# Moving the next half's first layer norm one expert step earlier, with its own PSUM banks and a new place for its statistics

A Trainium2 kernel in raw Bass, reviewed for correctness before it was run.

## The reference

~~~python
import numpy as np
import jax
import jax.numpy as jnp
def _softmax(x, axis=-1):
    return jax.nn.softmax(x, axis=axis)
def _gelu(x):
    return jax.nn.gelu(x, approximate=True)
def _silu(x):
    return jax.nn.silu(x)
def _sigmoid(x):
    return jax.nn.sigmoid(x)
def _layernorm(x, axis=-1, eps=1e-05):
    m = jnp.mean(x, axis=axis, keepdims=True)
    v = jnp.var(x, axis=axis, keepdims=True)
    return (x - m) / jnp.sqrt(v + eps)
def _scatter_add(tgt, idx, src, axis=0):
    return tgt.at[idx].add(src)
def _segment_sum(src, seg, n):
    return jax.ops.segment_sum(src, seg, n)
kernel_name = 'mk_vit_tower_d1_tok_img2048_r4_d8a93a'
def setup_inputs(seed: int=0):
    np.random.seed(seed)
    _w = jnp.asarray
    def _rec_inputs():
        import jax
        import jax.numpy as jnp
        _rk = jax.random.key(seed)
        x = -0.0043416 + 0.998921 * jax.random.normal(jax.random.fold_in(_rk, 1), (64, 64, 64, 2), jnp.float32)
        return x
    x = _rec_inputs()
    def _L0_tok_setup():
        import jax, jax.numpy as jnp
        import numpy as np
        H, N, CH = (64, 64, 1)
        def _r2c(x):
            return x[..., 0] + 1j * x[..., 1]
        def _bilinear(dt, Ac, Bc):
            n = Ac.shape[-1]
            I = jnp.eye(n, dtype=Ac.dtype)
            half = (dt.astype(Ac.real.dtype) / 2)[:, None]
            A_back = I - half * Ac
            A_fwd = I + half * Ac
            dB = dt.astype(Ac.dtype) * jnp.linalg.solve(A_back, Bc[..., None])[..., 0]
            dA = jnp.linalg.solve(A_back, A_fwd)
            return (dA, dB)
        def _krylov(L, dA, dB):
            x = dB[..., None]
            A_ = dA
            while x.shape[-1] < L:
                x = jnp.concatenate([x, jnp.einsum('hnm,hml->hnl', A_, x)], axis=-1)
                A_ = A_ @ A_
            return x[..., :L]
        key = jax.random.key(seed)
        kA, kB, kC, kdt = jax.random.split(key, 4)
        M = jax.random.normal(kA, (H, N, N, 2), dtype=jnp.float32) / np.float32(np.sqrt(N))
        Mc = _r2c(M)
        Ac = 0.5 * (Mc - jnp.conjugate(jnp.swapaxes(Mc, -1, -2))) - 0.5 * jnp.eye(N, dtype=Mc.dtype)
        A = jnp.stack([Ac.real, Ac.imag], axis=-1)
        B = jax.random.normal(kB, (H, N, 2), dtype=jnp.float32)
        C = jax.random.normal(kC, (CH, H, N, 2), dtype=jnp.float32)
        log_dt = jax.random.uniform(kdt, (H, 1), dtype=jnp.float32, minval=np.float32(np.log(0.001)), maxval=np.float32(np.log(0.1)))
        return {'A': A, 'B': B, 'C': C, 'log_dt': log_dt, 'L': 512}
    _L0_tok_all = _L0_tok_setup()
    _L0_tok_in = {k: v for k, v in _L0_tok_all.items() if k in ('A', 'B', 'log_dt')}
    del _L0_tok_all
    def _L0_attn_setup():
        import jax, jax.numpy as jnp
        import numpy as np
        B, T, C = (4, 512, 512)
        N_HEAD = 16
        QK_HD = 128
        VO_HD = 128
        W_STD = 0.02
        key = jax.random.key(seed)
        ks = jax.random.split(key, 5)
        x = jax.random.normal(ks[0], (B, T, C), dtype=jnp.float32)
        Wq = jax.random.normal(ks[1], (N_HEAD * QK_HD, C), dtype=jnp.float32) * W_STD
        Wk = jax.random.normal(ks[2], (N_HEAD * QK_HD, C), dtype=jnp.float32) * W_STD
        Wv = jax.random.normal(ks[3], (N_HEAD * VO_HD, C), dtype=jnp.float32) * W_STD
        Wo = jax.random.normal(ks[4], (C, N_HEAD * VO_HD), dtype=jnp.float32) * W_STD
        return {'x': x, 'Wq': Wq, 'Wk': Wk, 'Wv': Wv, 'Wo': Wo}
    _L0_attn_all = _L0_attn_setup()
    _L0_attn_in = {k: v for k, v in _L0_attn_all.items() if k in ('Wq', 'Wk', 'Wv', 'Wo')}
    del _L0_attn_all
    def _L0_ffn_setup():
        import jax, jax.numpy as jnp
        import numpy as np
        B, S, D = (4, 512, 512)
        E = 8
        N_SHARE = 2
        N_ROUTED = E - N_SHARE
        H = 2048 // E
        key = jax.random.key(seed)
        ks = jax.random.split(key, 12)
        s = 0.02
        return {'x': jax.random.normal(ks[0], (B, S, D), jnp.float32), 'Wg': jax.random.normal(ks[1], (D, E), jnp.float32) * s, 'bg': jnp.zeros((E,), jnp.float32), 'Wgate': jax.random.normal(ks[2], (N_ROUTED, D, H), jnp.float32) * s, 'bgate': jnp.zeros((N_ROUTED, H), jnp.float32), 'Wup': jax.random.normal(ks[3], (N_ROUTED, D, H), jnp.float32) * s, 'bup': jnp.zeros((N_ROUTED, H), jnp.float32), 'Wdown': jax.random.normal(ks[4], (N_ROUTED, H, D), jnp.float32) * s, 'bdown': jnp.zeros((N_ROUTED, D), jnp.float32), 'Ws_up': jax.random.normal(ks[5], (D, N_SHARE * H), jnp.float32) * s, 'bs_up': jnp.zeros((N_SHARE * H,), jnp.float32), 'Ws_down': jax.random.normal(ks[6], (N_SHARE * H, D), jnp.float32) * s, 'bs_down': jnp.zeros((D,), jnp.float32)}
    _L0_ffn_all = _L0_ffn_setup()
    _L0_ffn_in = {k: v for k, v in _L0_ffn_all.items() if k in ('Wg', 'bg', 'Wgate', 'bgate', 'Wup', 'bup', 'Wdown', 'bdown', 'Ws_up', 'bs_up', 'Ws_down', 'bs_down')}
    del _L0_ffn_all
    return {'x': x, 'L0_tok_A': _L0_tok_in['A'], 'L0_tok_B': _L0_tok_in['B'], 'L0_tok_log_dt': _L0_tok_in['log_dt'], 'L0_attn_Wq': _L0_attn_in['Wq'], 'L0_attn_Wk': _L0_attn_in['Wk'], 'L0_attn_Wv': _L0_attn_in['Wv'], 'L0_attn_Wo': _L0_attn_in['Wo'], 'L0_ffn_Wg': _L0_ffn_in['Wg'], 'L0_ffn_bg': _L0_ffn_in['bg'], 'L0_ffn_Wgate': _L0_ffn_in['Wgate'], 'L0_ffn_bgate': _L0_ffn_in['bgate'], 'L0_ffn_Wup': _L0_ffn_in['Wup'], 'L0_ffn_bup': _L0_ffn_in['bup'], 'L0_ffn_Wdown': _L0_ffn_in['Wdown'], 'L0_ffn_bdown': _L0_ffn_in['bdown'], 'L0_ffn_Ws_up': _L0_ffn_in['Ws_up'], 'L0_ffn_bs_up': _L0_ffn_in['bs_up'], 'L0_ffn_Ws_down': _L0_ffn_in['Ws_down'], 'L0_ffn_bs_down': _L0_ffn_in['bs_down']}
def reference(x, L0_tok_A, L0_tok_B, L0_tok_log_dt, L0_attn_Wq, L0_attn_Wk, L0_attn_Wv, L0_attn_Wo, L0_ffn_Wg, L0_ffn_bg, L0_ffn_Wgate, L0_ffn_bgate, L0_ffn_Wup, L0_ffn_bup, L0_ffn_Wdown, L0_ffn_bdown, L0_ffn_Ws_up, L0_ffn_bs_up, L0_ffn_Ws_down, L0_ffn_bs_down):
    import jax
    import jax.numpy as jnp
    def _L0_tok_ref(A, B, C, log_dt, L):
        import jax, jax.numpy as jnp
        import numpy as np
        H, N, CH = (64, 64, 1)
        def _r2c(x):
            return x[..., 0] + 1j * x[..., 1]
        def _bilinear(dt, Ac, Bc):
            n = Ac.shape[-1]
            I = jnp.eye(n, dtype=Ac.dtype)
            half = (dt.astype(Ac.real.dtype) / 2)[:, None]
            A_back = I - half * Ac
            A_fwd = I + half * Ac
            dB = dt.astype(Ac.dtype) * jnp.linalg.solve(A_back, Bc[..., None])[..., 0]
            dA = jnp.linalg.solve(A_back, A_fwd)
            return (dA, dB)
        def _krylov(L, dA, dB):
            x = dB[..., None]
            A_ = dA
            while x.shape[-1] < L:
                x = jnp.concatenate([x, jnp.einsum('hnm,hml->hnl', A_, x)], axis=-1)
                A_ = A_ @ A_
            return x[..., :L]
        Ac, Bc, Cc = (_r2c(A), _r2c(B), _r2c(C))
        dt = jnp.exp(log_dt)
        dA, dB = _bilinear(dt, Ac, Bc)
        x = _krylov(L, dA, dB)
        k = jnp.einsum('chn,hnl->chl', Cc, x).real.astype(jnp.float32)
        return k
    def _L0_attn_ref(x, Wq, Wk, Wv, Wo):
        import jax, jax.numpy as jnp
        import numpy as np
        B, T, C = (4, 512, 512)
        N_HEAD = 16
        QK_HD = 128
        VO_HD = 128
        W_STD = 0.02
        b, t, c = x.shape
        q = (x @ Wq.T).reshape(b, t, N_HEAD, QK_HD).transpose(0, 2, 1, 3)
        k = (x @ Wk.T).reshape(b, t, N_HEAD, QK_HD).transpose(0, 2, 1, 3)
        v = (x @ Wv.T).reshape(b, t, N_HEAD, VO_HD).transpose(0, 2, 1, 3)
        scale = 1.0 / jnp.sqrt(jnp.asarray(QK_HD, dtype=x.dtype))
        att = jnp.einsum('bhqd,bhkd->bhqk', q, k) * scale
        causal = jnp.tril(jnp.ones((t, t), dtype=bool))
        att = jnp.where(causal, att, jnp.asarray(-jnp.inf, dtype=att.dtype))
        att = jax.nn.softmax(att, axis=-1)
        y = jnp.einsum('bhqk,bhkd->bhqd', att, v)
        y = y.transpose(0, 2, 1, 3).reshape(b, t, N_HEAD * VO_HD)
        return y @ Wo.T
    def _L0_ffn_ref(x, Wg, bg, Wgate, bgate, Wup, bup, Wdown, bdown, Ws_up, bs_up, Ws_down, bs_down):
        import jax, jax.numpy as jnp
        import numpy as np
        B, S, D = (4, 512, 512)
        E = 8
        N_SHARE = 2
        N_ROUTED = E - N_SHARE
        H = 2048 // E
        b, s, d = x.shape
        T = b * s
        n = Wgate.shape[0]
        xf = x.reshape(T, d)
        gate = xf @ Wg + bg
        vals, ids = jax.lax.top_k(gate, n)
        rows = jnp.arange(T)[:, None]
        masked = jnp.full_like(gate, -jnp.inf).at[rows, ids].set(vals)
        probs = jax.nn.softmax(masked, axis=-1)
        routed_mask = (ids[:, :, None] == jnp.arange(n)).any(axis=1)
        w = probs[:, :n] * routed_mask
        g = jnp.einsum('td,ndh->tnh', xf, Wgate) + bgate
        u = jnp.einsum('td,ndh->tnh', xf, Wup) + bup
        h = jax.nn.silu(g) * u
        eo = jnp.einsum('tnh,nhd->tnd', h, Wdown) + bdown
        routed_out = jnp.einsum('tnd,tn->td', eo, w)
        share = jax.nn.silu(xf @ Ws_up + bs_up) @ Ws_down + bs_down
        return (routed_out + share).reshape(b, s, d)
    h = _L0_tok_ref(L0_tok_A, L0_tok_B, x, L0_tok_log_dt, 512)
    h = h + _L0_attn_ref(_layernorm(h, axis=-1), L0_attn_Wq, L0_attn_Wk, L0_attn_Wv, L0_attn_Wo)
    h = h + _L0_ffn_ref(_layernorm(h, axis=-1), L0_ffn_Wg, L0_ffn_bg, L0_ffn_Wgate, L0_ffn_bgate, L0_ffn_Wup, L0_ffn_bup, L0_ffn_Wdown, L0_ffn_bdown, L0_ffn_Ws_up, L0_ffn_bs_up, L0_ffn_Ws_down, L0_ffn_bs_down)
    return h
_drawn_inputs = setup_inputs
def setup_inputs(seed=0):
    import zlib
    import numpy as np
    out = dict(_drawn_inputs(seed))
    spreads = {'L0_ffn_bg': (0.0, 0.343),
     'L0_ffn_bgate': (0.0, 0.542),
     'L0_ffn_bup': (0.0, 0.553),
     'L0_ffn_bdown': (0.0, 0.1),
     'L0_ffn_bs_up': (0.0, 0.1),
     'L0_ffn_bs_down': (0.0, 0.1)}
    factors = {}
    for name, (base, spread) in spreads.items():
        noise = np.random.default_rng([zlib.crc32(name.encode()), seed]).standard_normal(out[name].shape)
        drawn = base * np.exp(spread * noise) if base else spread * noise
        out[name] = jnp.asarray(drawn.astype(out[name].dtype))
    for name, factor in factors.items():
        out[name] = (out[name] * factor).astype(out[name].dtype)
    return out
~~~

## The kernel before

This version passed the check below.

Parts that the change does not touch are left out, as marked.

~~~python
from contextlib import ExitStack
import numpy as np
import concourse.bass as bass
from concourse import mybir
f32 = mybir.dt.float32
f32r = mybir.dt.float32r
ALU = mybir.AluOpType
ACT = mybir.ActivationFunctionType
AX = mybir.AxisListType.X
P = 128
HD, NS, SEQ, CH = 64, 64, 512, 64
QH, GH = 16, 4
NQ, NG = HD // QH, QH // GH
INV = 10
DBL = 8
XC = 2 ** DBL
D, NHEAD, DH = 512, 16, 128
KC = D // P
TOK = CH * HD
HALVES = 2
TH = TOK // HALVES
TG = 512
NTG, TPG = TH // TG, TG // P
NT = TH // P
T = HD
NEXP, TOPK, HID = 8, 6, 256
NSH = 2
HC = HID // P
ITEMS = NHEAD + TOPK + NSH
SCALE = float(DH) ** -0.5
MASKED = -1e30
EPS = 1e-5
WCOLS = 2 * KC * HID + HC * D
ACOLS = 3 * KC * DH + D
SCOLS = KC * HID + HC * D
# ... lines 36 to 41 left out
def ssm_steps():
    G = range(NG)
# ... lines 44 to 68 left out
def ssm_program(nc, ins, hbuf, m, s):
    PE, DV, AC = ssm_steps()
    SR = m["zmat"]
    ET = m["zmat_t"]
# ... lines 73 to 77 left out
    def bank_b(g):
        return m["bank"][NG + g][:, :]
    def a4(g, cols):
        return bank_a(g)[:, 0:GH * cols].rearrange("p (h c) -> p h c", h=GH)
    def b4(g, cols):
        return bank_b(g)[:, 0:GH * cols].rearrange("p (h c) -> p h c", h=GH)
    def heads(q):
        return bass.ds(q * QH, QH)
    def half_dt(q, cols, count=QH, at=0):
        return m["hdt"][:, bass.ds(q * QH + at, count)].unsqueeze(2).to_broadcast([P, count, cols])
    def sync(e, after_first):
# ... lines 89 to 113 left out
    def vector(e):
# ... lines 115 to 123 left out
        with e.Fori(0, NQ) as q:
# ... lines 125 to 141 left out
            for g in range(NG):
                e.wait_ge(s["act"], AC.after(q, "G", g))
                v.tensor_reduce(m["rowsum"][:, grp(g)], SR[:, grp(g), 0:128], axis=AX, op=ALU.add,
                                apply_absolute_value=True).then_inc(s["dve"], 1)
            e.wait_ge(s["norm_ready"], q + 1)
            v.reciprocal(m["alpha"][:, :], m["norm"][:, :]).then_inc(s["link"], 1)
            e.wait_ge(s["link"], links * q + 4)
            for g in range(NG):
# ... lines 150 to 243 left out
    def gpsimd(e, beside_inverse):
        with e.Fori(0, NQ) as q:
# ... lines 246 to 249 left out
            beside_inverse(q)
    def tensor(e):
        mm = nc.tensor.matmul
        def s_and_third(h):
            return SR[:, h, :].rearrange("p (b c) -> p b c", b=3)[:, 0:3:2, :]
        with e.Fori(0, NQ) as q:
# ... lines 256 to 284 left out
            for g in range(NG):
                e.wait_ge(s["dve"], DV.after(q, "T", 0, g))
                for i in range(GH):
                    h = g * GH + i
                    last = mm(a4(g, 128)[:, i, :], ET[:, h, :], m["b_all"][:, bass.ds(q * QH + h, P)],
                              start=True, stop=True)
                last.then_inc(s["pe"], 1)
            for j in range(DBL):
                n = 2 ** j
                for g in range(NG):
                    e.wait_ge(s["dve"], DV.after(q, "b", g) if j == 0 else DV.after(q, "T", j, g))
                    for i in range(GH):
                        h = g * GH + i
                        if n <= 64:
                            last = mm(a4(g, 128)[:, i, :], ET[:, h, :], s_and_third(h), start=True, stop=True)
                        else:
                            mm(a4(g, 128)[:, i, :], ET[:, h, :], SR[:, h, 0:128], start=True, stop=True)
                            last = mm(b4(g, n)[:, i, :], ET[:, h, :], m["xk"][:, h, 0:n], start=True, stop=True)
                    last.then_inc(s["pe"], 1)
                if j < DBL - 1:
# ... lines 305 to 307 left out
            for g in range(NG):
                e.wait_ge(s["act"], AC.after(q, "X", DBL - 1, g))
                for i in range(GH):
                    h = g * GH + i
                    last = mm(a4(g, 128)[:, i, :], SR[:, h, 0:128], m["cy"][:, h, :], start=True, stop=True)
                last.then_inc(s["pe"], 1)
            for g in range(NG):
                e.wait_ge(s["act"], AC.after(q, "Y", g))
                for i in range(GH):
                    h = g * GH + i
                    bank = bank_a(g) if i < 2 else bank_b(g)
                    last = mm(bank[:, (i % 2) * XC:(i % 2 + 1) * XC], m["cy"][:, h, :], m["xk"][:, h, :],
                              start=True, stop=True)
                last.then_inc(s["pe"], 1)
    return dict(sync=sync, store=store, vector=vector, scalar=scalar, gpsimd=gpsimd, tensor=tensor)
def token_program(nc, ins, hbuf, wscr, out, m, s):
    HU, VU = NHEAD * NTG, (TOPK + NSH) * NTG
    BQ, BK, BV, BS, BT, BY, BO0, BO1 = (m["bank"][i][:, :] for i in range(8))
    BO = [BO0, BO1, BT, BY]
    BL = [BO0, BO1]
    BR = [BT, BY]
    BG, BU = [BQ, BV], [BK, BS]
    def tile_cols(t):
        return slice(t * P, (t + 1) * P)
    def group_cols(tg):
        return slice(tg * TG, (tg + 1) * TG)
    def pairs(bank):
        return bank.rearrange("p (i c) -> p i c", i=TPG)
    def w_proj(k, which):
        return slice((which * KC + k) * DH, (which * KC + k + 1) * DH)
    W_OUT = slice(3 * KC * DH, ACOLS)
    def w_hid(k, which, j):
        at = (which * KC + k) * HID + j * P
        return slice(at, at + P)
    def w_down(j, shared):
        at = (1 if shared else 2) * KC * HID + j * D
        return slice(at, at + D)
    def three(out_ap, hi, lo, rhi, rlo, start, stop):
        nc.tensor.matmul(out_ap, hi, rhi, start=start, stop=False)
        nc.tensor.matmul(out_ap, hi, rlo, start=False, stop=False)
        return nc.tensor.matmul(out_ap, lo, rhi, start=False, stop=stop)
    def split_hi(dst, src):
        return nc.scalar.activation(dst, src, ACT.Copy)
    def split_lo(dst, src, hi):
        return nc.vector.tensor_tensor(dst, src, hi.bitcast(f32), ALU.subtract)
    def pieces(cols):
        step = -(-cols // 3 // P) * P
        return [(a, min(a + step, cols)) for a in range(0, cols, step)]
    def item_hi(e, n, par, cols, k):
        a, b = pieces(cols)[k]
        e.wait_ge(s["raw_loaded"], 16 * (n + 1))
        e.wait_ge(s["o_done"], 16 * (n - 1) + 1)
        nc.scalar.activation(m["whi"][:, par, a:b], m["raw"][:, a:b], ACT.Copy).then_inc(s["w_hi"], 1)
    def item_lo(e, n, par, cols, bias, between=()):
        for k, (a, b) in enumerate(pieces(cols)):
            e.wait_ge(s["w_hi"], 3 * n + k + 1)
            last = nc.gpsimd.tensor_tensor(m["wlo"][:, par, a:b], m["raw"][:, a:b],
                                           m["whi"][:, par, a:b].bitcast(f32), ALU.subtract)
            if bias and k == 2:
                last = nc.gpsimd.tensor_copy(m["ebias"][:, par, 0:bias], m["raw"][:, cols:cols + bias])
            if k < len(between):
                between[k]()
        last.then_inc(s["w_ready"], 1)
    def norm_group(hf, phase, tg):
        return (hf * 2 + phase) * NTG + tg
    def dve_stats(e, hf, phase, tg):
        v, g = nc.vector, norm_group(hf, phase, tg)
        if phase == 0:
            e.wait_ge(s["acc_loaded"][tg], 16 * (hf + 1))
        else:
            e.wait_ge(s["o_added"], 4 * (hf * (HU + VU) + HU - NTG + tg + 1) + 4)
        for i in range(TPG):
            last = v.bn_stats(m["stats"][:, i, :], m["acc"][:, tg * TPG + i, :])
        last.then_inc(s["ln_stats"], 1)
        e.wait_ge(s["ln_stats"], g + 1)
        e.sem_inc(s["turn_dve"], 1)
        for i in range(TPG):
            last = v.bn_aggr(m["mean_var"][:, i, :], m["stats"][:, i, :])
        last.then_inc(s["ln_aggr"], 1)
    def dve_normalise(e, hf, phase, tg, i):
        g = norm_group(hf, phase, tg)
        if i == 0:
            e.wait_ge(s["ln_rstd"], g + 1)
            e.sem_inc(s["turn_dve"], 1)
        e.wait_ge(s["xn_turned"], g * TPG + i + 1)
        e.sem_inc(s["turn_dve"], 1)
        nc.vector.tensor_scalar(m["xn"][:, i % 2, :], m["acc"][:, tg * TPG + i, :], m["mean_var"][:, i, 0:1],
                                m["rstd"][:, i:i + 1], ALU.subtract, ALU.mult).then_inc(s["xn_ready"], 1)
    def dve_norm(e, hf, phase, tg, i):
        tile = norm_group(hf, phase, tg) * TPG + i
        e.wait_ge(s["x_hi"], tile + 1)
        cols = tile_cols(tg * TPG + i)
        split_lo(m["xlo"][:, :, cols], pairs(BL[i % 2]), m["xhi"][:, :, cols]).then_inc(s["x_split"], 1)
    def dve_norm_alone(e, hf, phase, tg):
        dve_normalise(e, hf, phase, tg, 0)
        if phase == 1:
            dve_gate(e, hf, tg - 1)
        for i in range(TPG):
            if i + 1 < TPG:
                dve_normalise(e, hf, phase, tg, i + 1)
            dve_norm(e, hf, phase, tg, i)
    def dve_gate(e, hf, tg):
        e.wait_ge(s["gate_turned"], hf * NTG + tg + 1)
        nc.vector.tensor_tensor(m["gate"][:, tg * TPG:(tg + 1) * TPG, :],
                                BO1[:, 0:TPG * NEXP].rearrange("p (t x) -> p t x", t=TPG),
                                m["bg"][:, :].unsqueeze(1).to_broadcast([P, TPG, NEXP]), ALU.add).then_inc(s["gate_read"], 1)
    def pool_norm(e, hf, phase, tg):
        p, g = nc.gpsimd, norm_group(hf, phase, tg)
        e.wait_ge(s["ln_aggr"], g + 1)
        e.sem_inc(s["turn_pool"], 1)
        p.tensor_scalar(m["var_eps"][:, :], m["mean_var"][:, :, 1], EPS, None, ALU.add).then_inc(s["ln_eps"], 1)
        e.wait_ge(s["ln_eps"], g + 1)
        p.tensor_tensor(m["rstd"][:, :], m["var_eps"][:, :], m["neg_half"][:, :], ALU.pow).then_inc(s["ln_rstd"], 1)
    def act_norm(e, hf, phase, tg, i):
        e.wait_ge(s["xn_turned"], norm_group(hf, phase, tg) * TPG + i + 3)
        split_hi(m["xhi"][:, :, tile_cols(tg * TPG + i)], pairs(BL[i % 2])).then_inc(s["x_hi"], 1)
    def pe_norm(e, hf, phase, tg, i):
        tile = norm_group(hf, phase, tg) * TPG + i
        e.wait_ge(s["xn_ready"], tile + 1)
        e.wait_ge(s["x_split"], tile + 1)
        for k in range(KC):
            last = nc.tensor.transpose(pairs(BL[i % 2])[:, k, :], m["xn"][:, i % 2, tile_cols(k)], m["ident"][:, :])
        last.then_inc(s["xn_turned"], 1)
    def pe_gate(e, hf, tg):
        e.wait_ge(s["x_split"], (norm_group(hf, 1, tg) + 1) * TPG + 2)
        for k in range(KC):
            last = three(BO0[0:NEXP, :], m["wg_hi"][:, k, :], m["wg_lo"][:, k, :], m["xhi"][:, k, group_cols(tg)],
                         m["xlo"][:, k, group_cols(tg)], k == 0, k == KC - 1)
        last.then_inc(s["gate_done"], 1)
    def act_gate(e, hf, tg):
        e.wait_ge(s["gate_done"], hf * NTG + tg + 1)
        nc.scalar.activation(m["gate_t"][0:NEXP, :], BO0[0:NEXP, :], ACT.Copy).then_inc(s["gate_copied"], 1)
    def pe_turn_gate(e, hf, tg):
        e.wait_ge(s["gate_copied"], hf * NTG + tg + 1)
        e.sem_inc(s["turn_pe"], 1)
        for i in range(TPG):
            last = nc.tensor.transpose(BO1[:, i * NEXP:(i + 1) * NEXP], m["gate_t"][0:NEXP, tile_cols(i)],
                                       m["ident"][0:NEXP, 0:NEXP])
        last.then_inc(s["gate_turned"], 1)
    def norms_beside(step):
        inside = {("start", 0): (0, 1), ("first", 0): (0, 2), ("first", 1): (0, 3)}
        inside.update({("last", 5 + tg): (1, tg) for tg in range(3)})
        after = {("start", 0): (0, 2), ("first", 0): (0, 3)}
        after.update({("last", 4 + tg): (1, tg) for tg in range(NTG)})
        return inside.get(step), after.get(step)
    def pe_project(e, which, bank, free, done, u, n, hf, tg, par):
        if which == 1:
            e.wait_ge(s["w_ready"], n + 1)
            e.wait_ge(s["x_split"], hf * 2 * NT + (tg + 1) * TPG + 2)
        e.wait_ge(free, u + 1)
        for k in range(KC):
            w = w_proj(k, which)
            last = three(bank, m["whi"][:, par, w], m["wlo"][:, par, w], m["xhi"][:, k, group_cols(tg)],
                         m["xlo"][:, k, group_cols(tg)], k == 0, k == KC - 1)
        last.then_inc(done, 1)
    def pe_scores(e, u):
# ... lines 464 to 466 left out
        for i in range(TPG):
            c = tile_cols(i)
            last = nc.tensor.matmul(BS[:, c], m["qt"][:, c], m["kt"][:, c], start=True, stop=True)
        last.then_inc(s["s_done"], 1)
    def pe_turn_v(e, u):
# ... lines 472 to 475 left out
    def pe_turn_p(e, u, w):
        e.wait_ge(s["p_ready"], u + 1)
        e.wait_ge(s["o_added"], 4 * w + 3)
        for i in range(TPG):
            last = nc.tensor.transpose(BT[:, tile_cols(i)], m["prob"][:, i, :], m["ident"][:, :])
        last.then_inc(s["p_turned"], 1)
    def pe_mix(e, u, w):
        e.wait_ge(s["pt_ready"], u + 1)
        e.wait_ge(s["v_ready"], u + 2)
        e.wait_ge(s["o_added"], 4 * w + 4)
        for i in range(TPG):
            c = tile_cols(i)
            last = nc.tensor.matmul(BY[:, c], m["v"][:, c], m["pt"][:, c], start=True, stop=True)
        last.then_inc(s["y_done"], 1)
    def pe_out(e, u, w, par):
        e.wait_ge(s["y_split"], u + 1)
        for i in range(TPG):
            e.wait_ge(s["o_added"], 4 * w + i + 1)
            c = tile_cols(i)
            three(BO[i], m["yhi"][:, c], m["ylo"][:, c], m["whi"][:, par, W_OUT], m["wlo"][:, par, W_OUT],
                  True, True).then_inc(s["o_done"], 1)
    def over_heads(hf, step):
        step("start", 0, 0)
        for k in range(2 * NTG):
# ... lines 500 to 503 left out
    def pe_attention(e, hf):
        def step(where, pair, k):
            first, last = where == "start", where == "last" and k == 2 * NTG - 1
            beside, _ = norms_beside((where, k))
# ... lines 508 to 535 left out
            if beside:
                pe_norm(e, hf, *beside, 2)
                pe_norm(e, hf, *beside, 3)
                e.wait_ge(s["x_split"], (norm_group(hf, *beside) + 1) * TPG + 2)
            if not first:
                pe_out(e, u, w, par)
# ... lines 542 to 550 left out
    def act_attention(e, hf):
        def step(where, pair, k):
            first, last = where == "start", where == "last" and k == 2 * NTG - 1
            beside, _ = norms_beside((where, k))
# ... lines 555 to 568 left out
            if not first:
                e.wait_ge(s["y_done"], u + 1)
                split_hi(m["yhi"][:, :], BY).then_inc(s["y_hi"], 1)
            if beside:
                act_norm(e, hf, *beside, 0)
# ... lines 574 to 589 left out
    def add_output(e, w, tg, i):
        t = tg * TPG + i
        e.wait_ge(s["o_done"], 4 * w + i + 2)
        nc.vector.tensor_tensor(m["acc"][:, t, :], m["acc"][:, t, :], BO[i], ALU.add).then_inc(s["o_added"], 1)
    def dve_attention(e, hf):
        v = nc.vector
        rows = (slice(0, T), slice(T, P))
        def step(where, pair, k):
            first, last = where == "start", where == "last" and k == 2 * NTG - 1
            beside, after = norms_beside((where, k))
# ... lines 600 to 611 left out
            if not first:
                e.wait_ge(s["y_hi"], u + 1)
                split_lo(m["ylo"][:, :], BY, m["yhi"][:, :]).then_inc(s["y_split"], 1)
            if not last:
                e.wait_ge(s["s_done"], nxt + 1)
# ... lines 617 to 663 left out
    RT = NT // 2
# ... lines 665 to 698 left out
    ROUTE_SUB, ROUTE_END = 8, 17
# ... lines 700 to 709 left out
    def pe_turn_weights(e, hf, part):
        e.wait_ge(s["route"], (hf * 2 + part + 1) * ROUTE_END)
        for tg in (2 * part, 2 * part + 1):
            if part:
                e.wait_ge(s["wt_ready"], hf * NTG + tg - 1)
            else:
                e.sem_inc(s["turn_pe"], 1)
            for i in range(TPG):
                last = nc.tensor.transpose(BR[tg % 2][:, tile_cols(i)], m["ws"][:, (tg % 2) * TPG + i, :], m["ident"][:, :])
            last.then_inc(s["w_turned"], 1)
    def pe_hidden(e, v, r, n, hf, tg, par, shared, chunks=range(HC)):
        e.wait_ge(s["w_ready"], n + 1)
        e.wait_ge(s["x_split"], hf * 2 * NT + NT + (tg + 1) * TPG + 2)
        for j in chunks:
            for which, bank, done in ((0, BG[j], s["g_done"]), (1, BU[j], s["u_done"])):
                if which and shared:
                    continue
                if which:
                    e.wait_ge(s["u_used"], 2 * r + j + 1)
                else:
                    e.wait_ge(s["g_used"], 2 * v + j + 1)
                for k in range(KC):
                    c = w_hid(k, which, j)
                    last = three(bank, m["whi"][:, par, c], m["wlo"][:, par, c], m["xhi"][:, k, group_cols(tg)],
                                 m["xlo"][:, k, group_cols(tg)], k == 0, k == KC - 1)
                last.then_inc(done, 1)
    def pe_down(e, v, w, k8, par, shared, bias=False):
        slot = k8 % 2
        e.wait_ge(s["hid_split"], 2 * v + 4)
        for i in range(TPG):
            e.wait_ge(s["o_added"], 4 * w + i + 1)
            c = tile_cols(i)
            if bias:
                nc.tensor.matmul(BO[i], m["w3t"][:, tile_cols(k8 % NTG * TPG + i)], m["bd3"][:, :], start=True, stop=False)
            for j in range(HC):
                d = w_down(j, shared)
                last = three(BO[i], m["hhi"][:, slot, j, c], m["hlo"][:, slot, j, c], m["whi"][:, par, d],
                             m["wlo"][:, par, d], j == 0 and not bias, j == HC - 1)
            last.then_inc(s["o_done"], 1)
    def pe_first_norm(e, hf, w):
        e.wait_ge(s["o_added"], 4 * w + 2)
        e.sem_inc(s["turn_pe"], 1)
        for i in range(TPG):
            pe_norm(e, hf, 0, 0, i)
        e.wait_ge(s["x_split"], (norm_group(hf, 0, 0) + 1) * TPG + 2)
        e.sem_inc(s["turn_pe"], 1)
    def act_first_norm(e, hf):
        for i in range(TPG):
            act_norm(e, hf, 0, 0, i)
    def pe_experts(e, hf):
        v0, w0, r0, n0 = hf * VU, hf * (HU + VU) + HU, hf * TOPK * NTG, hf * ITEMS + NHEAD
        def step(at, item, k, shared, next_shared, last=False):
            if not last:
                pe_hidden(e, v0 + at + 1, r0 + at + 1, n0 + item + (1 if k % NTG == NTG - 1 else 0), hf,
                          (k + 1) % NTG, (k + 1) // NTG % 2, next_shared)
            else:
                pe_first_norm(e, hf + 1, w0 + at)
            pe_down(e, v0 + at, w0 + at, k, k // NTG, shared, bias=shared and k >= NTG)
        with e.Fori(0, 2) as pair:
            for k in range(8):
                step(pair * 8 + k, pair * 2 + k // NTG, k, False, False)
        for k in range(8):
            step(16 + k, 4 + k // NTG, k, False, k == 7)
        for k in range(8):
            step(24 + k, 6 + k // NTG, k, True, True, last=k == 7)
    def act_experts(e, hf):
        v0, r0, n0 = hf * VU, hf * TOPK * NTG, hf * ITEMS + NHEAD
        def hidden(at, k, shared):
            silu(at, k)
            split(at, k, shared)
        def silu(at, k):
            par, v = k // NTG, v0 + at
            for j in range(HC):
                e.wait_ge(s["g_done"], 2 * v + j + 1)
                e.wait_ge(s["hid_split"], 2 * v + j + 1)
                nc.scalar.activation(m["sg"][:, j, :], BG[j], ACT.Silu,
                                     bias=m["ebias"][:, par, j:j + 1]).then_inc(s["g_used"], 1)
        def split(at, k, shared):
            slot, v, r = k % 2, v0 + at, r0 + at
            for j in range(HC):
                if shared:
                    e.wait_ge(s["g_used"], 2 * v + j + 3)
                else:
                    e.wait_ge(s["hd_ready"], 2 * r + j + 5)
                split_hi(m["hhi"][:, slot, j, :], m["sg"][:, j, :]).then_inc(s["hid_hi"], 1)
        def step(at, item, k, next_shared, cols, last=False):
            if not last:
                hidden(at + 1, (k + 1) % 8, next_shared)
            else:
                act_first_norm(e, hf + 1)
            if k % NTG < 3:
                item_hi(e, n0 + item + 1, (k // NTG + 1) % 2, cols, k % NTG)
        silu(0, 0)
        for tg in (2, 3):
            act_weights(e, hf, tg)
        split(0, 0, False)
        with e.Fori(0, 2) as pair:
            for k in range(8):
                step(pair * 8 + k, pair * 2 + k // NTG, k, False, WCOLS)
        for k in range(8):
            step(16 + k, 4 + k // NTG, k, k == 7, WCOLS if k < NTG else SCOLS)
        for k in range(8):
            step(24 + k, 6 + k // NTG, k, True, SCOLS if k < NTG else ACOLS, last=k == 7)
    def dve_experts(e, hf):
        vec = nc.vector
        v0, w0, r0 = hf * VU, hf * (HU + VU) + HU, hf * TOPK * NTG
        def hidden(at, half_at, k, shared):
            par, slot = k // NTG, k % 2
            v, r = v0 + at, r0 + at
            for j in range(HC if not shared else 0):
                e.wait_ge(s["g_used"], 2 * v + j + 3)
                e.wait_ge(s["u_done"], 2 * r + j + 1)
                vec.scalar_tensor_tensor(m["sg"][:, j, :], BU[j], m["ebias"][:, par, HC + j:HC + j + 1],
                                         m["sg"][:, j, :], ALU.add, ALU.mult).then_inc(s["u_used"], 1)
                e.wait_ge(s["u_used"], 2 * r + j + 3)
                e.wait_ge(s["wb_loaded"][slot], 16 * (hf * (TOPK * NTG // 2) + half_at + 1))
                vec.tensor_tensor(m["sg"][:, j, :], m["sg"][:, j, :], m["wb"][:, slot, :], ALU.mult).then_inc(s["hd_ready"], 1)
            for j in range(HC):
                e.wait_ge(s["hid_hi"], 2 * v + j + 1)
                split_lo(m["hlo"][:, slot, j, :], m["sg"][:, j, :], m["hhi"][:, slot, j, :]).then_inc(s["hid_split"], 1)
        def step(at, half_next, k, next_shared, before_last=False, last=False):
            if not last:
                hidden(at + 1, half_next, (k + 1) % 8, next_shared)
            else:
                dve_norm_alone(e, hf + 1, 0, 0)
            if before_last:
                dve_stats(e, hf + 1, 0, 0)
            for i in range(TPG):
                add_output(e, w0 + at, k % NTG, i)
        hidden(0, 0, 0, False)
        with e.Fori(0, 2) as pair:
            for k in range(8):
                step(pair * 8 + k, pair * 4 + (k + 1) // 2, k, False)
        for k in range(8):
            step(16 + k, 8 + (k + 1) // 2, k, k == 7)
        for k in range(8):
            step(24 + k, None, k, True, before_last=k == 6, last=k == 7)
    def load_item(e, n, src, cols):
        e.wait_ge(s["w_ready"], n)
        e.dma_start(m["raw"][:, 0:cols], src).then_inc(s["raw_loaded"], 16)
    def load_acc(e, half, tg):
        t0 = half * NT + tg * TPG
        e.dma_start(m["acc"][:, tg * TPG:(tg + 1) * TPG, :],
                    tokens(hbuf)[:, t0:t0 + TPG, :]).then_inc(s["acc_loaded"][tg], 16)
    def tokens(dram):
        return dram.rearrange("c h l -> (c h) l").rearrange("(t p) l -> p t l", p=P)
    def sync(e):
        for half in range(HALVES):
            n0 = half * ITEMS
            if half == 0:
                for tg in range(NTG):
                    load_acc(e, 0, tg)
            with e.Fori(1, NHEAD) as head:
                load_item(e, n0 + head, ins["wattn"][bass.ds(head, 1), :, :].squeeze(0), ACOLS)
            load_item(e, n0 + NHEAD, ins["wexp"][0], WCOLS + 2 * HC)
            for tg in range(NTG):
                e.wait_ge(s["wt_ready"], half * NTG + tg + 1)
# ... lines 867 to 875 left out
            with e.Fori(0, TOPK - 1) as ex:
                load_item(e, n0 + NHEAD + 1 + ex, ins["wexp"][bass.ds(ex + 1, 1), :, :].squeeze(0), WCOLS + 2 * HC)
                for tg in range(NTG):
                    weights_back(ex, tg)
            load_item(e, n0 + NHEAD + TOPK, ins["wsh"][0], SCOLS + HC)
            for tg in range(NTG):
                weights_back(TOPK - 1, tg)
            load_item(e, n0 + NHEAD + TOPK + 1, ins["wsh"][1], SCOLS + HC)
            load_item(e, n0 + ITEMS, ins["wattn"][0], ACOLS)
            def store_group(tg):
                w = half * (HU + VU) + HU + VU - NTG + tg
                e.wait_ge(s["o_added"], 4 * (w + 1) + 4)
                e.dma_start(tokens(out)[:, half * NT + tg * TPG:half * NT + (tg + 1) * TPG, :],
                            m["acc"][:, tg * TPG:(tg + 1) * TPG, :]).then_inc(s["out_stored"][tg], 16)
# ... lines 890 to 897 left out
            next_group(NTG - 1)
        e.wait_ge(s["raw_loaded"], 16 * (HALVES * ITEMS + 1))
        e.wait_ge(s["acc_loaded"][0], 16 * (HALVES + 1))
    def vector(e):
        dve_stats(e, 0, 0, 0)
        dve_norm_alone(e, 0, 0, 0)
        with e.Fori(0, HALVES) as hf:
            dve_stats(e, hf, 0, 1)
            dve_attention(e, hf)
            dve_route(e, hf, 0)
            dve_norm_alone(e, hf, 1, NTG - 1)
            dve_gate(e, hf, NTG - 1)
            dve_route(e, hf, 1)
            dve_experts(e, hf)
    def scalar(e):
        act_first_norm(e, 0)
        with e.Fori(0, HALVES) as hf:
            act_attention(e, hf)
            act_gate(e, hf, NTG - 2)
            act_gate_exp(e, hf, 0)
            for i in range(TPG):
                act_norm(e, hf, 1, NTG - 1, i)
            act_gate(e, hf, NTG - 1)
            for tg in (0, 1):
                act_weights(e, hf, tg)
            act_gate_exp(e, hf, 1)
            act_experts(e, hf)
    def tensor(e):
        for i in range(TPG):
            pe_norm(e, 0, 0, 0, i)
        with e.Fori(0, HALVES) as hf:
            pe_attention(e, hf)
            first = hf * VU, hf * TOPK * NTG, hf * ITEMS + NHEAD, hf, 0, 0, False
            e.wait_ge(s["o_added"], 4 * (hf * (HU + VU) + HU) + 2)
            pe_gate(e, hf, NTG - 2)
            pe_hidden(e, *first, chunks=[0])
            pe_turn_gate(e, hf, NTG - 2)
            e.wait_ge(s["gate_read"], hf * NTG + NTG - 1)
            for i in range(TPG):
                pe_norm(e, hf, 1, NTG - 1, i)
            pe_gate(e, hf, NTG - 1)
            pe_turn_gate(e, hf, NTG - 1)
# ... lines 940 to 942 left out
            e.wait_ge(s["wt_ready"], (hf + 1) * NTG)
            e.sem_inc(s["turn_pe"], 1)
            pe_experts(e, hf)
    def gpsimd(e):
        pool_norm(e, 0, 0, 0)
        with e.Fori(0, HALVES) as hf:
            n0 = hf * ITEMS
            for tg in range(1, 3):
                pool_norm(e, hf, 0, tg)
            item_lo(e, n0 + 1, 1, ACOLS, 0, between=[lambda: pool_norm(e, hf, 0, 3)])
            item_lo(e, n0 + 2, 0, ACOLS, 0)
            with e.Fori(1, NHEAD // 2 - 1) as pair:
                for k in range(2):
                    item_lo(e, n0 + pair * 2 + k + 1, (k + 1) % 2, ACOLS, 0)
            item_lo(e, n0 + NHEAD - 1, 1, ACOLS, 0)
            item_lo(e, n0 + NHEAD, 0, WCOLS, 2 * HC,
                    between=[lambda tg=tg: pool_norm(e, hf, 1, tg) for tg in range(2)])
            pool_norm(e, hf, 1, 2)
            pool_norm(e, hf, 1, 3)
            with e.Fori(0, 2) as pair:
                for k in range(2):
                    item_lo(e, n0 + NHEAD + pair * 2 + k + 1, (k + 1) % 2, WCOLS, 2 * HC)
            item_lo(e, n0 + NHEAD + TOPK - 1, 1, WCOLS, 2 * HC)
            for k in range(2):
                item_lo(e, n0 + NHEAD + TOPK + k, k, SCOLS, HC)
            item_lo(e, n0 + ITEMS, 0, ACOLS, 0)
            pool_norm(e, hf + 1, 0, 0)
    def first_item_hi(e, q):
        e.wait_ge(s["raw_loaded"], 16)
        part = bass.ds(q * (ACOLS // NQ), ACOLS // NQ)
        nc.scalar.activation(m["whi"][:, 0, part], m["raw"][:, part], ACT.Copy).then_inc(s["first_hi"], 1)
    def first_item_lo(e, q):
        part = bass.ds(q * (ACOLS // NQ), ACOLS // NQ)
        e.wait_ge(s["first_hi"], q + 1)
        nc.gpsimd.tensor_tensor(m["wlo"][:, 0, part], m["raw"][:, part], m["whi"][:, 0, part].bitcast(f32),
                                ALU.subtract).then_inc(s["first_lo"], 1)
    return dict(sync=sync, vector=vector, scalar=scalar, tensor=tensor, gpsimd=gpsimd,
                first_item_hi=first_item_hi, first_item_lo=first_item_lo)
def program(nc, ins, out):
    hbuf = nc.dram_tensor("hidden_rows", [CH, HD, SEQ], f32, kind="Internal").ap()
    wscr = nc.dram_tensor("routed_weights", [HALVES, NEXP, TH], f32, kind="Internal").ap()
    buffers, sems = {}, {}
    with ExitStack() as ctx:
        buffers.update({n: ctx.enter_context(nc.sbuf_tensor(n, shape, dt)) for n, shape, dt in (
            ("whi", [P, 2, WCOLS], f32r), ("wlo", [P, 2, WCOLS], f32r), ("raw", [P, WCOLS + 2 * HC], f32),
            ("ebias", [P, 2, 2 * HC], f32), ("xn", [P, 2, D], f32),
            ("ident", [P, P], f32), ("mask", [P, T], f32), ("tri", [P, NEXP, NEXP], f32),
            ("neg_half", [P, TPG], f32), ("sign", [P, 1], f32),
            ("stats", [P, TPG, 6], f32), ("mean_var", [P, TPG, 2], f32), ("var_eps", [P, TPG], f32),
            ("rstd", [P, TPG], f32), ("wg_raw", [P, KC, NEXP], f32), ("wg_hi", [P, KC, NEXP], f32r),
            ("wg_lo", [P, KC, NEXP], f32r), ("bg", [P, NEXP], f32), ("bd3", [P, D], f32r),
            ("gate", [P, NT, NEXP], f32), ("keep", [P, NT, NEXP], f32), ("gmax", [P, NT], f32),
            ("w8", [P, NT, NEXP], f32), ("w8hi", [P, NT, NEXP], f32r),
            ("b_all", [P, HD + P - 1], f32), ("hdt", [P, HD], f32), ("rowsum", [P, QH], f32),
            ("alpha", [P, QH], f32), ("norm", [P, QH], f32))})
        at = nc.sbuf_base
        size = 4 * (3 * NT * D + 10 * 1024)
        ctx.enter_context(nc.sbuf_tensor("arena", [P, size // 4], f32))
# ... lines 1001 to 1006 left out
        lay(0, (("a_all", [HD, NS], f32), ("at_all", [HD, NS], f32), ("c_all", [HD, CH], f32),
                ("zmat", [QH, 3 * NS], f32), ("zmat_t", [QH, P], f32), ("xk", [QH, XC], f32),
                ("cy", [QH, P], f32), ("outb", [QH, XC], f32), ("tmp", [QH, NS], f32)))
        work = lay(0, (("acc", [NT, D], f32), ("xhi", [KC, TH], f32r), ("xlo", [KC, TH], f32r)))
        after_att = lay(work, [(n, [TG], f32) for n in ("qt", "kt", "vt", "v", "pt", "gate_t")]
            + [("yhi", [TG], f32r), ("ylo", [TG], f32r), ("prob", [TPG, P], f32), ("sm", [TPG, T], f32),
# ... lines 1013 to 1019 left out
        buffers["bank"] = [ctx.enter_context(nc.psum_tensor(f"bank{i}", [P, 512], f32)) for i in range(8)]
        sems.update({n: ctx.enter_context(nc.semaphore(n)) for n in (
# ... lines 1022 to 1030 left out
        for n, k in (("small_in", 2), ("ssm_in", 3), ("rows_out", 2 * NG), ("acc_loaded", NTG), ("out_stored", NTG),
                     ("w_out", NTG), ("wb_loaded", 2), ("bd_part", 3)):
            sems[n] = [ctx.enter_context(nc.semaphore(f"{n}{i}")) for i in range(k)]
# ... lines 1034 to 1038 left out
        def _(e):
            ssm["sync"](e, lambda: e.dma_start(m["raw"][:, 0:ACOLS], ins["wattn"][0]).then_inc(s["raw_loaded"], 16))
            e.dma_start(m["wg_raw"][:, :, :], ins["wg"]).then_inc(s["wg_loaded"], 16)
            e.dma_start(m["bg"][:, :], ins["bg"].partition_broadcast(P)).then_inc(s["bg_loaded"], 16)
            e.wait_ge(s["zeroed"], 4)
            for k in range(3):
                e.dma_start(m["xn"][32 * k:32 * k + TOPK + 1, 0, :], ins["bdown"]).then_inc(s["bd_part"][k], 16)
            e.sem_inc(s["outb_free"], 1)
            ssm["store"](e)
            tok["sync"](e)
        @block.gpsimd
        def _(e):
            p = nc.gpsimd
            p.memset(m["ident"][:, :], 0.0).then_inc(s["zeroed"], 1)
            p.memset(m["mask"][:, :], 0.0).then_inc(s["zeroed"], 1)
            p.memset(m["tri"][:, :, :], 1.0).then_inc(s["zeroed"], 1)
            p.memset(m["xn"][:, 0, :], 0.0).then_inc(s["zeroed"], 1)
            p.memset(m["w8"][:, :, :], 0.0).then_inc(s["zeroed"], 1)
            e.wait_ge(s["zeroed"], 5)
# ... lines 1058 to 1089 left out
        def _(e):
# ... lines 1091 to 1098 left out
            nc.scalar.activation(m["bd3"][0:64, :], m["xn"][0:64, 0, :], ACT.Copy)
            nc.scalar.activation(m["bd_tmp"][64:128, :], m["xn"][64:128, 0, :], ACT.Copy).then_inc(s["bd_hi"], 1)
            tok["scalar"](e)
        @block.tensor
# ... lines 1103 to 1111 left out
def kernel(x, L0_tok_A, L0_tok_B, L0_tok_log_dt, L0_attn_Wq, L0_attn_Wk, L0_attn_Wv, L0_attn_Wo, L0_ffn_Wg,
# ... lines 1113 to 1143 left out
    ins = {n: nc.dram_tensor(f"in_{n}", v.shape, mybir.dt.from_np(v.dtype), kind="ExternalInput").ap()
           for n, v in arrays.items()}
    out = nc.dram_tensor("out", [CH, HD, D], f32, kind="ExternalOutput").ap()
# ... lines 1147 to 1150 left out
~~~

## The change

The first layer norm of the next half used to run in the last shared-expert step, where it borrowed BO0 and BO1 and held up that step's down projection. The shared experts never touch the up-projection banks, so this norm now transposes into `BU` (BK and BS) and runs beside the down projection one step earlier. Its statistics move to the end of step k == 5. The Pool's rstd computation moves between two pieces of the next attention weight's low split, so the chain is ready in time.

~~~diff
--- before.py
+++ after.py
@@ -323,9 +323,8 @@
 def token_program(nc, ins, hbuf, wscr, out, m, s):
     HU, VU = NHEAD * NTG, (TOPK + NSH) * NTG
     BQ, BK, BV, BS, BT, BY, BO0, BO1 = (m["bank"][i][:, :] for i in range(8))
     BO = [BO0, BO1, BT, BY]
-    BL = [BO0, BO1]
     BR = [BT, BY]
     BG, BU = [BQ, BV], [BK, BS]
     def tile_cols(t):
         return slice(t * P, (t + 1) * P)
@@ -369,8 +368,10 @@
                 between[k]()
         last.then_inc(s["w_ready"], 1)
     def norm_group(hf, phase, tg):
         return (hf * 2 + phase) * NTG + tg
+    def norm_bank(phase, tg, i):
+        return (BU if (phase, tg) == (0, 0) else [BO0, BO1])[i % 2]
     def dve_stats(e, hf, phase, tg):
         v, g = nc.vector, norm_group(hf, phase, tg)
         if phase == 0:
             e.wait_ge(s["acc_loaded"][tg], 16 * (hf + 1))
@@ -396,9 +397,9 @@
     def dve_norm(e, hf, phase, tg, i):
         tile = norm_group(hf, phase, tg) * TPG + i
         e.wait_ge(s["x_hi"], tile + 1)
         cols = tile_cols(tg * TPG + i)
-        split_lo(m["xlo"][:, :, cols], pairs(BL[i % 2]), m["xhi"][:, :, cols]).then_inc(s["x_split"], 1)
+        split_lo(m["xlo"][:, :, cols], pairs(norm_bank(phase, tg, i)), m["xhi"][:, :, cols]).then_inc(s["x_split"], 1)
     def dve_norm_alone(e, hf, phase, tg):
         dve_normalise(e, hf, phase, tg, 0)
         if phase == 1:
             dve_gate(e, hf, tg - 1)
@@ -419,15 +420,15 @@
         e.wait_ge(s["ln_eps"], g + 1)
         p.tensor_tensor(m["rstd"][:, :], m["var_eps"][:, :], m["neg_half"][:, :], ALU.pow).then_inc(s["ln_rstd"], 1)
     def act_norm(e, hf, phase, tg, i):
         e.wait_ge(s["xn_turned"], norm_group(hf, phase, tg) * TPG + i + 3)
-        split_hi(m["xhi"][:, :, tile_cols(tg * TPG + i)], pairs(BL[i % 2])).then_inc(s["x_hi"], 1)
+        split_hi(m["xhi"][:, :, tile_cols(tg * TPG + i)], pairs(norm_bank(phase, tg, i))).then_inc(s["x_hi"], 1)
     def pe_norm(e, hf, phase, tg, i):
         tile = norm_group(hf, phase, tg) * TPG + i
         e.wait_ge(s["xn_ready"], tile + 1)
         e.wait_ge(s["x_split"], tile + 1)
         for k in range(KC):
-            last = nc.tensor.transpose(pairs(BL[i % 2])[:, k, :], m["xn"][:, i % 2, tile_cols(k)], m["ident"][:, :])
+            last = nc.tensor.transpose(pairs(norm_bank(phase, tg, i))[:, k, :], m["xn"][:, i % 2, tile_cols(k)], m["ident"][:, :])
         last.then_inc(s["xn_turned"], 1)
     def pe_gate(e, hf, tg):
         e.wait_ge(s["x_split"], (norm_group(hf, 1, tg) + 1) * TPG + 2)
         for k in range(KC):
@@ -745,34 +746,28 @@
                 d = w_down(j, shared)
                 last = three(BO[i], m["hhi"][:, slot, j, c], m["hlo"][:, slot, j, c], m["whi"][:, par, d],
                              m["wlo"][:, par, d], j == 0 and not bias, j == HC - 1)
             last.then_inc(s["o_done"], 1)
-    def pe_first_norm(e, hf, w):
-        e.wait_ge(s["o_added"], 4 * w + 2)
-        e.sem_inc(s["turn_pe"], 1)
-        for i in range(TPG):
-            pe_norm(e, hf, 0, 0, i)
-        e.wait_ge(s["x_split"], (norm_group(hf, 0, 0) + 1) * TPG + 2)
-        e.sem_inc(s["turn_pe"], 1)
-    def act_first_norm(e, hf):
-        for i in range(TPG):
-            act_norm(e, hf, 0, 0, i)
     def pe_experts(e, hf):
         v0, w0, r0, n0 = hf * VU, hf * (HU + VU) + HU, hf * TOPK * NTG, hf * ITEMS + NHEAD
-        def step(at, item, k, shared, next_shared, last=False):
+        def step(at, item, k, shared, next_shared, norm=False, last=False):
             if not last:
                 pe_hidden(e, v0 + at + 1, r0 + at + 1, n0 + item + (1 if k % NTG == NTG - 1 else 0), hf,
                           (k + 1) % NTG, (k + 1) // NTG % 2, next_shared)
-            else:
-                pe_first_norm(e, hf + 1, w0 + at)
+            if norm:
+                pe_norm(e, hf + 1, 0, 0, 0)
+                pe_norm(e, hf + 1, 0, 0, 1)
             pe_down(e, v0 + at, w0 + at, k, k // NTG, shared, bias=shared and k >= NTG)
+            if norm:
+                pe_norm(e, hf + 1, 0, 0, 2)
+                pe_norm(e, hf + 1, 0, 0, 3)
         with e.Fori(0, 2) as pair:
             for k in range(8):
                 step(pair * 8 + k, pair * 2 + k // NTG, k, False, False)
         for k in range(8):
             step(16 + k, 4 + k // NTG, k, False, k == 7)
         for k in range(8):
-            step(24 + k, 6 + k // NTG, k, True, True, last=k == 7)
+            step(24 + k, 6 + k // NTG, k, True, True, norm=k == 6, last=k == 7)
     def act_experts(e, hf):
         v0, r0, n0 = hf * VU, hf * TOPK * NTG, hf * ITEMS + NHEAD
         def hidden(at, k, shared):
             silu(at, k)
@@ -791,13 +786,14 @@
                     e.wait_ge(s["g_used"], 2 * v + j + 3)
                 else:
                     e.wait_ge(s["hd_ready"], 2 * r + j + 5)
                 split_hi(m["hhi"][:, slot, j, :], m["sg"][:, j, :]).then_inc(s["hid_hi"], 1)
-        def step(at, item, k, next_shared, cols, last=False):
+        def step(at, item, k, next_shared, cols, norm=False, last=False):
             if not last:
                 hidden(at + 1, (k + 1) % 8, next_shared)
-            else:
-                act_first_norm(e, hf + 1)
+            if norm:
+                for i in range(TPG):
+                    act_norm(e, hf + 1, 0, 0, i)
             if k % NTG < 3:
                 item_hi(e, n0 + item + 1, (k // NTG + 1) % 2, cols, k % NTG)
         silu(0, 0)
         for tg in (2, 3):
@@ -808,9 +804,9 @@
                 step(pair * 8 + k, pair * 2 + k // NTG, k, False, WCOLS)
         for k in range(8):
             step(16 + k, 4 + k // NTG, k, k == 7, WCOLS if k < NTG else SCOLS)
         for k in range(8):
-            step(24 + k, 6 + k // NTG, k, True, SCOLS if k < NTG else ACOLS, last=k == 7)
+            step(24 + k, 6 + k // NTG, k, True, SCOLS if k < NTG else ACOLS, norm=k == 6, last=k == 7)
     def dve_experts(e, hf):
         vec = nc.vector
         v0, w0, r0 = hf * VU, hf * (HU + VU) + HU, hf * TOPK * NTG
         def hidden(at, half_at, k, shared):
@@ -826,25 +822,32 @@
                 vec.tensor_tensor(m["sg"][:, j, :], m["sg"][:, j, :], m["wb"][:, slot, :], ALU.mult).then_inc(s["hd_ready"], 1)
             for j in range(HC):
                 e.wait_ge(s["hid_hi"], 2 * v + j + 1)
                 split_lo(m["hlo"][:, slot, j, :], m["sg"][:, j, :], m["hhi"][:, slot, j, :]).then_inc(s["hid_split"], 1)
-        def step(at, half_next, k, next_shared, before_last=False, last=False):
+        def step(at, half_next, k, next_shared, stats=False, norm=False, last=False):
             if not last:
                 hidden(at + 1, half_next, (k + 1) % 8, next_shared)
-            else:
-                dve_norm_alone(e, hf + 1, 0, 0)
-            if before_last:
-                dve_stats(e, hf + 1, 0, 0)
+            if norm:
+                for i in range(2):
+                    dve_normalise(e, hf + 1, 0, 0, i)
+                for i in range(2):
+                    dve_norm(e, hf + 1, 0, 0, i)
+                    dve_normalise(e, hf + 1, 0, 0, i + 2)
             for i in range(TPG):
                 add_output(e, w0 + at, k % NTG, i)
+            if norm:
+                for i in range(2, 4):
+                    dve_norm(e, hf + 1, 0, 0, i)
+            if stats:
+                dve_stats(e, hf + 1, 0, 0)
         hidden(0, 0, 0, False)
         with e.Fori(0, 2) as pair:
             for k in range(8):
                 step(pair * 8 + k, pair * 4 + (k + 1) // 2, k, False)
         for k in range(8):
             step(16 + k, 8 + (k + 1) // 2, k, k == 7)
         for k in range(8):
-            step(24 + k, None, k, True, before_last=k == 6, last=k == 7)
+            step(24 + k, None, k, True, stats=k == 5, norm=k == 6, last=k == 7)
     def load_item(e, n, src, cols):
         e.wait_ge(s["w_ready"], n)
         e.dma_start(m["raw"][:, 0:cols], src).then_inc(s["raw_loaded"], 16)
     def load_acc(e, half, tg):
@@ -909,9 +912,10 @@
             dve_gate(e, hf, NTG - 1)
             dve_route(e, hf, 1)
             dve_experts(e, hf)
     def scalar(e):
-        act_first_norm(e, 0)
+        for i in range(TPG):
+            act_norm(e, 0, 0, 0, i)
         with e.Fori(0, HALVES) as hf:
             act_attention(e, hf)
             act_gate(e, hf, NTG - 2)
             act_gate_exp(e, hf, 0)
@@ -964,10 +968,10 @@
                     item_lo(e, n0 + NHEAD + pair * 2 + k + 1, (k + 1) % 2, WCOLS, 2 * HC)
             item_lo(e, n0 + NHEAD + TOPK - 1, 1, WCOLS, 2 * HC)
             for k in range(2):
                 item_lo(e, n0 + NHEAD + TOPK + k, k, SCOLS, HC)
-            item_lo(e, n0 + ITEMS, 0, ACOLS, 0)
-            pool_norm(e, hf + 1, 0, 0)
+            item_lo(e, n0 + ITEMS, 0, ACOLS, 0,
+                    between=[lambda: None, lambda: pool_norm(e, hf + 1, 0, 0)])
     def first_item_hi(e, q):
         e.wait_ge(s["raw_loaded"], 16)
         part = bass.ds(q * (ACOLS // NQ), ACOLS // NQ)
         nc.scalar.activation(m["whi"][:, 0, part], m["raw"][:, part], ACT.Copy).then_inc(s["first_hi"], 1)
~~~

## The check

The check is the build for the chip, then a run in the instruction-level simulator with its race detector on. The run must end, and the outputs must be finite and agree with the reference within bounds. The ways it can end:

A. it passes
B. a data race: two accesses to the same memory (SBUF, PSUM or DRAM) that nothing orders, a PSUM bank conflict among them
C. a semaphore race: a wait that different increments can meet, or an increment or clear that is not ordered with a wait and can change what the wait sees
D. deadlock or hang: instructions wait on each other for ever, whether the build finds the cycle, the simulator stops, or the run times out
E. NaN or inf turns up in an output or on the way
F. wrong values: finite, but they differ from the reference by more than the check allows
G. a read of memory that was never written or still holds another tile's data, or an access out of bounds
H. the build refuses the kernel: no space, an operand or instruction that the hardware rules do not allow, or a check of the builder such as low-precision accumulation
I. the chip stops the program with an error

## The review, before the run

The numbers below use `at` 24..31 for the shared steps of one half. The moved norm is group g = (hf+1)*8.

**Order across engines (deadlock).**
- PE runs hidden(30), down(29), hidden(31), norm 0, norm 1, down(30), norm 2, norm 3, down(31).
- DVE runs hidden(30), add(29), stats, hidden(31), normalise 0 and 1, norm 0, normalise 2, norm 1, normalise 3, add(30), norm 2 and 3, add(31).
- ACT runs silu/split(30), item_hi piece 1, silu/split(31), act_norm 0..3, item_hi piece 2.
- Pool runs piece 0, piece 1, `pool_norm`, piece 2.

The stats wait for `acc_loaded[0]`, which needs tile group 0 stored; that store needs add(28). Part of the sync tail is not shown. The old stats ran after add(29) and before add(30), and the new ones see the same adds finished, so of the adds the tail can require nothing new.

`pool_norm` needs piece 1, which ACT issues at k == 5 before any norm wait. Piece 2 needs ACT after its four `act_norm` calls, and nothing in the norm needs piece 2. There is no cycle.

PE norm 0 needs normalise 0, which follows DVE hidden(31). That needs ACT split(31), which needs PE hidden(31), already issued. down(30) needs add(29), done at k == 5. norm 2 needs normalise 2 and the split of tile 0; both precede add(30) on DVE and do not depend on it.

**Banks BK and BS.** `if which and shared: continue` keeps `pe_hidden` off them for at 24..31. Their last expert reader is the routed `scalar_tensor_tensor` at r = 23. It precedes normalise 0 on DVE, and PE waits on `xn_ready`. Within the group, tile 2 reuses BK only after `x_split >= tile + 1`, so tile 0 has been read by ACT and DVE.

The next K projection waits for `x_split` at hf*32 + 4 + 2, which is all four tiles. The scores into BS follow that projection.

**First trip.** BK and BS are SSM banks 1 and 3. The norm's data comes from `hbuf`, and token group 0 spans all heads. Every SSM row must therefore be stored, and every final bank read, before `acc_loaded[0]` lets DVE raise `xn_ready`.

**BO0 and BO1.** Norm (0,1) of the next half writes them after down(31). Its `xn_ready` comes from DVE after add(31) in program order, so dropping the `o_added` wait of `pe_first_norm` loses nothing. The skill page on PSUM says two engines on one bank and quadrant collide even at different addresses. Each crossing here is ordered by bank.

**xhi and xlo.** The norm overwrites the columns of token group 0, last read by hidden(28). ACT waited for `g_done` of 28 before writing, and DVE follows ACT through `x_hi`.

**acc, xn, mean_var, rstd.** add(30) and add(31) touch groups 2 and 3, while the norm reads group 0. Normalise 2 and 3 wait for tiles 0 and 1 to be turned. rstd is rewritten only after `ln_aggr`, which follows the old reads on DVE.

**Counts.** `xn_ready`, `xn_turned`, `x_hi` and `x_split` still rise by four for this group. ACOLS = 2048 splits into 768, 768 and 512, so `w_hi` still rises by three. The two `between` entries run after pieces 0 and 1, and `last` stays piece 2, so `w_ready` rises once. The final trip's dummy norm for half 2 has its load: the closing wait expects `acc_loaded[0]` at 48.

**Names and numerics.** All three uses of `BL` in view are replaced, and `norm_bank` compares Python integers. A use in an unseen line would stop the build, but that is unlikely. The arithmetic is unchanged.

**Least trust:** the handover of BK and BS into the unseen start of `pe_attention`. The visible `x_split` wait in `pe_project` covers it.

A 87%, B 4%, C 2%, D 4%, E 0.5%, F 1%, G 0.5%, H 1%, I 0%.

Forecast: A.

## The result

The version passed the check.

## An earlier try

An earlier version of this change deadlocked:

~~~text
DeadlockException: Deadlock detected!
simulate(): machine quiescent with 7 timeline(s) still parked — deadlock:
  core 0 I-12954: parked on SemWait { wait: SyncWait { sync_type: semaphore, id: 131, ant_name: Some("xn_ready"), wait_mode: sem_ge_reg, wait_value: None, wait_reg: Some("PE_tmp_12951") }, receive_overhead_ns: 12 }
  core 0 I-13147: parked on DeviceAcquire { device: Engine { engine: Pool, component: WAIT_STAGE }, role: OTHER, parts: DeviceParts { mask: 65535, mode: 0 } }
  core 0 I-356: parked on SemWait { wait: SyncWait { sync_type: semaphore, id: 165, ant_name: Some("o_added"), wait_mode: sem_ge_imm, wait_value: Some(384), wait_reg: None }, receive_overhead_ns: 0 }
  core 0 I-4460: parked on SemWait { wait: SyncWait { sync_type: semaphore, id: 130, ant_name: Some("ln_rstd"), wait_mode: sem_ge_reg, wait_value: None, wait_reg: Some("DVE_tmp_4439") }, receive_overhead_ns: 11 }
  core 0 I-6406: parked on SemWait { wait: SyncWait { sync_type: semaphore, id: 132, ant_name: Some("xn_turned"), wait_mode: sem_ge_reg, wait_value: None, wait_reg: Some("Activation_tmp_6403") }, receive_overhead_ns: 8 }
[cut]
~~~

From that version to this one:

~~~diff
--- before.py
+++ after.py
@@ -963,20 +963,20 @@
                     between=[lambda tg=tg: pool_norm(e, hf, 1, tg) for tg in range(2)])
             pool_norm(e, hf, 1, 2)
             pool_norm(e, hf, 1, 3)
             with e.Fori(0, 2) as pair:
                 for k in range(2):
                     item_lo(e, n0 + NHEAD + pair * 2 + k + 1, (k + 1) % 2, WCOLS, 2 * HC)
             item_lo(e, n0 + NHEAD + TOPK - 1, 1, WCOLS, 2 * HC)
             for k in range(2):
                 item_lo(e, n0 + NHEAD + TOPK + k, k, SCOLS, HC)
-            item_lo(e, n0 + ITEMS, 0, ACOLS, 0)
-            pool_norm(e, hf + 1, 0, 0)
+            item_lo(e, n0 + ITEMS, 0, ACOLS, 0,
+                    between=[lambda: None, lambda: pool_norm(e, hf + 1, 0, 0)])
     def first_item_hi(e, q):
         e.wait_ge(s["raw_loaded"], 16)
         part = bass.ds(q * (ACOLS // NQ), ACOLS // NQ)
         nc.scalar.activation(m["whi"][:, 0, part], m["raw"][:, part], ACT.Copy).then_inc(s["first_hi"], 1)
     def first_item_lo(e, q):
         part = bass.ds(q * (ACOLS // NQ), ACOLS // NQ)
         e.wait_ge(s["first_hi"], q + 1)
         nc.gpsimd.tensor_tensor(m["wlo"][:, 0, part], m["raw"][:, part], m["whi"][:, 0, part].bitcast(f32),
                                 ALU.subtract).then_inc(s["first_lo"], 1)
~~~

## Why

The earlier try decides the main point. It differs from this version only in the last `item_lo` and `pool_norm` in `gpsimd`, and it deadlocked.

**The cycle of the earlier try, in code order.** The next attention weight is item n = hf*24 + 24, with `ACOLS` = 2048, cut into pieces of 768, 768 and 512.
- On ACT, `item_hi` runs at `k % NTG < 3`, so pieces 0, 1 and 2 fall at k = 4, 5 and 6. At k == 6 the four `act_norm` calls stand before piece 2.
- Pool ran the whole `item_lo(e, n0 + ITEMS, 0, ACOLS, 0)` and then `pool_norm(e, hf + 1, 0, 0)`. Piece 2 there waits at `e.wait_ge(s["w_hi"], 3 * n + k + 1)` for ACT's piece 2.
- ACT was held before piece 2 in `act_norm`, waiting for `xn_turned` from PE.
- PE was held in `pe_norm`, waiting for `xn_ready` from DVE.
- DVE was held in `dve_normalise`, waiting for `ln_rstd` from Pool, which comes after Pool's piece 2.

The printout shows the waits on `xn_turned`, `xn_ready` and `ln_rstd`. The parked `o_added` value 384 equals `4 * (w + 1) + 4` with w = 94. That is `store_group(2)` of half 0, which waits for the adds of `at` = 30. On DVE those adds follow the first normalise, so the sync engine is a victim and not part of the ring. The Pool line shown names only its wait stage; that a `w_hi` wait sits there follows from the code, as the list is cut.

**Why this version has no ring.** `between=[lambda: None, lambda: pool_norm(e, hf + 1, 0, 0)]` runs the norm after piece 1. ACT issues piece 1 at k == 5, before any wait for this norm. The statistics come at the end of k == 5 on DVE. Piece 2 still waits for ACT, but nothing in the norm needs it. In the version before the change, `act_first_norm` stood at k == 7, after piece 2, so Pool's old order was sound there.

**Banks.** `norm_bank` sends this group to BK and BS. `pe_hidden` skips them with `if which and shared: continue`. Their last expert reader is the routed `scalar_tensor_tensor`, ahead of the normalise on DVE, and PE waits for `xn_ready`. PE, ACT and DVE call the same helper with the same `(phase, tg, i)`; one use left on BO0 and BO1 would have read or written another bank than the other two engines.

**Return to attention.** The final `x_split` wait of `pe_first_norm` is gone. At `which == 1`, `pe_project` still waits for `hf * 2 * NT + (tg + 1) * TPG + 2`, which for tile group 0 covers all four tiles.

**Waits around the down projection.** On DVE, norms 0 and 1 and all four normalises stand before `add_output` of k == 6. On PE, norms 0 and 1 stand before `pe_down`, and norms 2 and 3 after it. Those adds need that `pe_down`, and norms 0 and 1 need none of those adds. Moving normalise 0 behind the adds on DVE would put PE's norm 0 and DVE's adds in wait for each other (not run).

**Counts.** The group still adds four to each of `xn_ready`, `xn_turned`, `x_hi` and `x_split`, and `w_ready` still rises once per item.

**Not settled.** No run shows whether the move saves time. The start of `pe_attention` and part of the sync tail are not printed, so their share rests on the passing run.

## On a chip

The Trainium skill's PSUM page says that two engines on one bank and quadrant at once raise an error and that colliding reads mostly return wrong data, so the new handovers of BK and BS would have to hold under real timing. As far as the code is printed they are ordered with semaphores, but nothing shown is a chip run.

## The review in hindsight

The forecast was right. The deciding step was "`pool_norm` needs piece 1, which ACT issues at k == 5 before any norm wait", followed by "nothing in the norm needs piece 2". That is the exact edge on which the earlier try hung: with `pool_norm` after piece 2, the chain from ACT through PE and DVE closes on Pool. The review found it by writing each engine's order out by `at` number and placing Pool's three pieces against ACT's last two `item_hi` calls.

Its place of least trust, the handover of BK and BS into attention, was not where the earlier try broke. The review answered it with a visible wait in the same paragraph, so the ranking cost nothing. The Pool order depended more finely on one line and could have been named instead.

## What to carry to other kernels

When a stage moves earlier on several engines, write each engine's instruction order around the new place and look for unrelated work that changed sides. Here the last piece of a weight split that used to precede the norm on ACT came to follow it, and the helper engine's old order then closed a ring. Check every engine in the chain, including one that does only a small step such as the rstd, because a blocking wait for other work ahead of that step holds up the whole chain.
